# A change to a kernel

A Trainium2 kernel in Tile for eight cores. Each change is traced through the code before it is run; then its result is given, and at the end why.

## The inputs

From the reference program:

~~~python
kernel_name = 'mk_xattn_seq_d1_seqx_r2_e61799'
~~~

The reference program's inputs, by name, type and shape, before any split over the cores:

~~~text
x: bfloat16 [2, 2048, 576]
ctx_1152: bfloat16 [2, 128, 576]
L0_xattn_Wq: bfloat16 [576, 576]
L0_xattn_Wk: bfloat16 [576, 576]
L0_xattn_Wv: bfloat16 [576, 576]
L0_xattn_Wo: bfloat16 [576, 576]
L0_xattn_Wk_vip: bfloat16 [576, 576]
L0_xattn_Wv_vip: bfloat16 [576, 576]
L0_xattn_Wo_vip: bfloat16 [576, 576]
~~~

## The kernel

This version passes the check below.

~~~python
import numpy as np
import ml_dtypes
from concourse import bass, mybir
from concourse.libnrt import PhysicalAddress, get_dma_mask_from_physical, logical_to_physical_core_id
BF = mybir.dt.bfloat16
F32 = mybir.dt.float32
ALU = mybir.AluOpType
ACT = mybir.ActivationFunctionType
AX = mybir.AxisListType
ENG = mybir.EngineType
SHIFT = 60.0
LIMIT = 120.0
TS = [0, 128, 256, 384, 448]
SZ = [128, 128, 128, 128, 128]
def input_shard_spec():
    quad = ("core_b", "hbm")
    return {
        "x": ("core_a", quad, None),
        "ctx_1152": ("core_a", None, None),
        "L0_xattn_Wk": (quad, None),
        "L0_xattn_Wv": (quad, None),
        "L0_xattn_Wk_vip": (quad, None),
        "L0_xattn_Wv_vip": (quad, None),
        "L0_xattn_Wo_vip": (None, quad),
    }
def phys_of(arm, rank):
    lg = arm.logical - arm.logical % 8 + rank
    return PhysicalAddress.from_phys(logical_to_physical_core_id(lg, arm.node_id_4, trn_type="TRN2"))
def head_slot(h):
    if h < 12:
        return h // 3, h % 3
    return 4 + (h - 12) // 2, (h - 12) % 2
def kernel(tc, ins, outs):
    nc = tc.nc
    x, ctx = ins["x"], ins["ctx_1152"]
    wsl = [ins["L0_xattn_" + n] for n in ("Wk", "Wv", "Wk_vip", "Wv_vip")]
    wq, wo, wov = ins["L0_xattn_Wq"], ins["L0_xattn_Wo"], ins["L0_xattn_Wo_vip"]
    out = outs[0]
    NT = 4
    bf = ml_dtypes.bfloat16
    cst = np.zeros((128, 464), np.float32)
    cst[:, 0:128] = np.eye(128)
    vc = np.zeros((128, 4, 48), np.float32)
    vc[:120, :, 36] = 1
    vc[120:, :, 37] = 1
    for k in range(8):
        vc[120 + k, :, 38 + k] = 1
    cst[:, 128:320] = vc.reshape(128, 192)
    cst[:120, 320] = 1
    cst[:36, 321] = 1
    cst[36:72, 322] = 1
    cst[:, 323] = 1
    for h in range(16):
        j, i = head_slot(h)
        cst[36 * i:36 * i + 36, 324 + 16 * j + h] = 1
    c_cst = nc.inline_tensor(cst.astype(bf), name="c_cst")
    ind = np.zeros((6, 6, 3, 128), np.float32)
    for i in range(3):
        ind[2 * i, :, i, :120] = 1
        ind[2 * i + 1, :, i, 120:] = 1
    c_ind = nc.inline_tensor(ind.astype(bf), name="c_ind")
    with tc.sbuf_pool(name="sb", bufs=1) as sb, tc.sbuf_pool(name="wk", bufs=2) as wk, \
            tc.psum_pool(name="ps", bufs=6) as ps, tc.psum_pool(name="ps2", bufs=1) as ps2:
        cst_sb = sb.tile([128, 464], BF, name="cst_sb")
        ident = cst_sb[:, 0:128]
        mask = sb.tile([128, 3], F32, name="mask")
        w_sb = sb.tile([72, 4, 2, 576], BF, name="w_sb")
        wo_sb = sb.tile([96, 6, 576], BF, name="wo_sb")
        wov_sb = sb.tile([96, 6, 144], BF, name="wov_sb")
        x_all = sb.tile([128, NT, 576], BF, name="x_all")
        warm = sb.tile([128, 512], BF, name="warm")
        ctx_sb = sb.tile([128, 576], BF, name="ctx_sb")
        wq_sb = sb.tile([96, 6, 576], BF, name="wq_sb")
        ctxT = sb.tile([128, 5, 128], BF, name="ctxT")
        wT = sb.tile([128, 5, 4, 144], BF, name="wT")
        wovT = sb.tile([72, 2, 576], BF, name="wovT")
        kT = sb.tile([72, 2, 128], BF, name="kT")
        v_src = sb.tile([128, 4, 48], BF, name="v_src")
        vvbd = sb.tile([72, 2, 128], BF, name="vvbd")
        vo_src = sb.tile([32, 576], BF, name="vo_src")
        K_bd = sb.tile([128, 6, 384], BF, name="K_bd")
        V_aug = sb.tile([128, 16, 48], BF, name="V_aug")
        VO = sb.tile([128, 576], BF, name="VO")
        wqT = sb.tile([128, 5, 576], BF, name="wqT")
        woT = sb.tile([128, 5, 576], BF, name="woT")
        xT = [sb.tile([128, 5, 256], BF, name=f"xT{h}") for h in range(2)]
        qT = [sb.tile([128, 2, 6, 128], BF, name=f"qT{h}") for h in range(2)]
        m_pad = sb.tile([128, 6, 128], BF, name="m_pad")
        every = [sb.tile([128, 8, 576], BF, name=f"every{i}") for i in range(NT)]
        xf = x[0]
        nc.vector.memset(warm[:], 0.0)
        nc.vector.memset(K_bd[:], 0.0)
        def load_w(n, eng):
            eng.dma_start(out=w_sb[:, n], in_=wsl[n].rearrange("(g p) d -> p g d", g=2))
        def load_x(h, eng):
            eng.dma_start(out=x_all[:, 2 * h:2 * h + 2, :], in_=xf[256 * h:256 * h + 256].rearrange("(i p) d -> p i d", p=128))
        nc.sync.dma_start(out=cst_sb[:], in_=c_cst[:])
        nc.scalar.dma_start(out=ctx_sb[:], in_=ctx[0])
        load_w(0, nc.sync)
        load_w(2, nc.scalar)
        load_w(1, nc.sync)
        load_w(3, nc.scalar)
        nc.sync.dma_start(out=wq_sb[:], in_=wq.rearrange("(a p) d -> p a d", p=96))
        load_x(0, nc.sync)
        load_x(1, nc.sync)
        nc.sync.dma_start(out=K_bd[108:114, :, :], in_=c_ind[:].rearrange("p j i k -> p j (i k)"))
        for h in range(2):
            nc.vector.memset(qT[h][64:128], 0.0)
        nc.vector.memset(ctxT[0:64, 4], 0.0)
        nc.vector.memset(wqT[0:64, 4], 0.0)
        nc.gpsimd.memset(vvbd[:], 0.0)
        nc.gpsimd.memset(woT[0:64, 4], 0.0)
        nc.gpsimd.tensor_copy(mask[:], cst_sb[:, 320:323])
        nc.gpsimd.tensor_copy(v_src[:].rearrange("p h d -> p (h d)"), cst_sb[:, 128:320])
        qsq = [sb.tile([128, 6, 256], BF, name=f"qsq{h}") for h in range(2)]
        ksq = sb.tile([72, 2, 128], BF, name="ksq")
        bias = sb.tile([128, 1], F32, name="bias")
        nc.gpsimd.memset(bias[:], -SHIFT)
        dummy = sb.tile([1, 1], F32, name="dummy")
        nc.vector.memset(dummy[:], 0.0)
        nc.scalar.activation(dummy[:], dummy[:], ACT.Exp)
        cnt = [0]
        def evac(dst, src):
            cnt[0] += 1
            if cnt[0] % 2:
                nc.vector.tensor_copy(dst, src)
            else:
                nc.scalar.copy(dst, src)
        alt = [0]
        def bank(shape, dt):
            alt[0] += 1
            return ps.tile(shape, dt, tag="t", name="bank")
        def q_one(h, j):
            e0 = 108 * j if j < 4 else 432 + 72 * (j - 4)
            ne = 108 if j < 4 else 72
            qp = ps.tile([128, 2, 128], F32, tag="t", name="qp")
            for t in range(5):
                nc.tensor.matmul(qp[0:ne], wqT[:, t, e0:e0 + ne], xT[h][:, t, :], start=t == 0, stop=t == 4)
            nc.scalar.copy(qT[h][0:ne, :, j, :], qp[0:ne])
        def q_sq(h, j):
            ne = 108 if j < 4 else 72
            nc.vector.tensor_tensor(qsq[h][0:ne, j, :].rearrange("p (i r) -> p i r", i=2), qT[h][0:ne, :, j, :], qT[h][0:ne, :, j, :], ALU.mult)
        def q_norm(h, qn):
            for i in range(2):
                for j in range(6):
                    ne = 108 if j < 4 else 72
                    nc.tensor.matmul(qn[:, i, :], qsq[h][0:ne, j, 128 * i:128 * i + 128], cst_sb[0:ne, 324 + 16 * j:340 + 16 * j],
                                     start=j == 0, stop=j == 5)
        def s_pair(i, jj):
            q = qT[i // 2][:, i % 2]
            mp = m_pad[:, :, 108:114].rearrange("p j (i t) -> p t j i", t=2)
            j0 = 2 * jj
            nb = 3 if j0 < 4 else 2
            nk = 36 * nb
            s = ps2.tile([128, 2, 512], F32, tag="s", name="s")
            for u in range(2):
                nc.tensor.matmul(s[:, u, 0:128 * nb], q[0:nk, j0 + u, :], K_bd[0:nk, j0 + u, 0:128 * nb], start=True, stop=True)
            sv = s[:, :, 0:128 * nb].rearrange("p j (i k) -> p j i k", k=128)
            nc.vector.tensor_reduce(mp[:, 0, j0:j0 + 2, 0:nb], sv[:, :, :, 0:120], AX.X, ALU.max, negate=True)
            nc.vector.tensor_reduce(mp[:, 1, j0:j0 + 2, 0:nb], sv[:, :, :, 120:128], AX.X, ALU.max, negate=True)
        def m_move(i):
            mt = ps.tile([128, 6, 128], BF, tag="t", name="mt")
            for j in range(6):
                nc.tensor.transpose(mt[:, j, :], m_pad[:, j, :], ident)
            q = qT[i // 2][96:128, i % 2]
            nc.vector.tensor_tensor(q, q, mt[96:128], ALU.add)
        def probs(i, g):
            q = qT[i // 2][:, i % 2]
            st = ps.tile([128, 4, 128], F32, tag="t", name="st")
            for u in range(4):
                j, b = head_slot(4 * g + u)
                nc.tensor.matmul(st[:, u, :], K_bd[0:114, j, 128 * b:128 * b + 128], q[0:114, j, :], start=True, stop=True)
            nc.scalar.activation(pT[i][:, 4 * g:4 * g + 4, :], st[:], ACT.Exp, bias=bias[:], scale=1.0 / 6.0)
        def pv_norm(i):
            oq = oqs[i]
            pv = ps2.tile([128, 2, 512], F32, tag="s", name="pv")
            pvv = pv[:, :, 0:368].rearrange("p g (h d) -> p g h d", h=8)
            for h in range(16):
                nc.tensor.matmul(pvv[:, h // 8, h % 8, :], pT[i][:, h, :], V_aug[:, h, 0:46], start=True, stop=True)
            r = wk.tile([128, 2, 8, 2], F32, name="r")
            nc.vector.reciprocal(r[:], pvv[:, :, :, 36:38])
            nc.vector.tensor_tensor(oq[:, 0:576].rearrange("p (g h d) -> p g h d", g=2, h=8), pvv[:, :, :, 0:36],
                                    r[:, :, :, 0:1].to_broadcast([128, 2, 8, 36]), ALU.mult)
            nc.vector.tensor_tensor(oq[:, 576:704].rearrange("p (g h d) -> p g h d", g=2, h=8), pvv[:, :, :, 38:46],
                                    r[:, :, :, 1:2].to_broadcast([128, 2, 8, 8]), ALU.mult)
        def o_trans(i):
            ot = ps.tile([128, 6, 128], BF, tag="t", name="ot")
            for t in range(6):
                c0 = TS[t] if t < 5 else 576
                nc.tensor.transpose(ot[:, t, :], oqs[i][:, c0:c0 + 128], ident)
            return ot
        def o_proj(i, n):
            op = ps.tile([128, 288], F32, tag="t", name="op")
            cs = slice(288 * n, 288 * n + 288)
            for t in range(6):
                rhs = woT[:, t, cs] if t < 5 else VO[:, cs]
                nc.tensor.matmul(op[:], oTs[i][:, t, :], rhs, start=t == 0, stop=t == 5)
            return op
        def o_add(i, n, op):
            cs = slice(288 * n, 288 * n + 288)
            nc.vector.tensor_tensor(every[i][:, 0, cs], op[:], x_all[:, i, cs], ALU.add)
        pT = [wk.tile([128, 16, 128], BF, name="pT") for i in range(NT)]
        oqs = [wk.tile([128, 704], BF, name="oq") for i in range(NT)]
        oTs = [wk.tile([128, 6, 128], BF, name="oT") for i in range(NT)]
        def keep_warm(n):
            wp = ps.tile([128, 512], F32, tag="t", name="wp")
            for k in range(n):
                nc.tensor.matmul(wp[:], warm[:, 0:128], warm[:], start=True, stop=True)
        def x_trans(i):
            pt = ps.tile([128, 5, 128], BF, tag="t", name="xt")
            for t in range(5):
                nc.tensor.transpose(pt[:, t, :], x_all[:, i, TS[t]:TS[t] + 128], ident)
            (nc.vector.tensor_copy if i % 2 else nc.scalar.copy)(xT[i // 2][:, :, 128 * (i % 2):128 * (i % 2) + 128], pt[:])
        def sq_trans(dst, src, t):
            wt = ps.tile([128, 6, 96], BF, tag="t", name="wt")
            for a in range(6):
                nc.tensor.transpose(wt[:, a, :], src[:, a, TS[t]:TS[t] + 128], ident[0:96, 0:96])
            p0 = 64 if t == 4 else 0
            (nc.scalar.copy if t % 2 else nc.vector.tensor_copy)(dst[p0:128, t], wt[p0:128].rearrange("p a e -> p (a e)"))
        def wo_trans(t):
            sq_trans(woT, wo_sb, t)
        def w_trans(n):
            pt = ps.tile([128, 5, 144], BF, tag="t", name="pt")
            for t in range(5):
                for g in range(2):
                    nc.tensor.transpose(pt[:, t, 72 * g:72 * g + 72], w_sb[:, n, g, TS[t]:TS[t] + 128], ident[0:72, 0:72])
            evac(wT[:, 0:3, n], pt[:, 0:3])
            evac(wT[:, 3:5, n], pt[:, 3:5])
        def wov_trans():
            for g in range(2):
                pt = ps.tile([72, 576], BF, tag="t", name="pt")
                for a in range(6):
                    nc.tensor.transpose(pt[:, 96 * a:96 * a + 96], wov_sb[:, a, 72 * g:72 * g + 72], ident[0:96, 0:96])
                nc.vector.tensor_copy(wovT[:, g], pt[:])
        def vo_mult():
            for n in range(2):
                vop = ps.tile([128, 288], F32, tag="t", name="vop")
                for g in range(2):
                    nc.tensor.matmul(vop[:], vvbd[:, g, :], wovT[:, g, 288 * n:288 * n + 288], start=g == 0, stop=g == 1)
                nc.scalar.copy(vo_src[:, 288 * n:288 * n + 288], vop[0:32, :])
        with tc.manual_schedule(engines={ENG.PE, ENG.DVE, ENG.Activation}):
            keep_warm(7)
            pt = ps.tile([128, 5, 128], BF, tag="t", name="ct")
            for t in range(5):
                nc.tensor.transpose(pt[:, t, :], ctx_sb[:, TS[t]:TS[t] + 128], ident)
            nc.vector.tensor_copy(ctxT[:, 0:4], pt[:, 0:4])
            nc.scalar.copy(ctxT[64:128, 4], pt[64:128, 4])
            w_trans(0)
            w_trans(2)
            w_trans(1)
            w_trans(3)
            kp = ps.tile([72, 2, 128], F32, tag="t", name="kp")
            for g in range(2):
                for t in range(5):
                    nc.tensor.matmul(kp[:, g, 0:120], wT[:, t, 0, 72 * g:72 * g + 72], ctxT[:, t, 0:120], start=t == 0, stop=t == 4)
                for t in range(5):
                    nc.tensor.matmul(kp[:, g, 120:128], wT[:, t, 2, 72 * g:72 * g + 72], ctxT[:, t, 120:128], start=t == 0, stop=t == 4)
            ksum = wk.tile([72, 2, 2, 1], F32, name="ksum")
            groups = [slice(0, 120), slice(120, 128)]
            for a, gs in enumerate(groups):
                nc.vector.tensor_reduce(ksum[:, :, a, :], kp[:, :, gs], AX.X, ALU.add)
            for a, gs in enumerate(groups):
                n = gs.stop - gs.start
                nc.vector.scalar_tensor_tensor(kT[:, :, gs], ksum[:, :, a, :].to_broadcast([72, 2, n]), -1.0 / n, kp[:, :, gs], ALU.mult, ALU.add)
            nc.vector.tensor_tensor(ksq[:], kT[:], kT[:], ALU.mult)
            vp = ps.tile([128, 144], F32, tag="t", name="vp")
            for t in range(5):
                nc.tensor.matmul(vp[:], ctxT[:, t, :], wT[:, t, 1, :], start=t == 0, stop=t == 4)
            nc.vector.tensor_scalar(v_src[:, :, 0:36], vp[:].rearrange("p (h d) -> p h d", h=4), mask[:, 0:1], None, ALU.mult)
            vvp = ps.tile([72, 2, 8], F32, tag="t", name="vvp")
            for g in range(2):
                for t in range(5):
                    nc.tensor.matmul(vvp[:, g, :], wT[:, t, 3, 72 * g:72 * g + 72], ctxT[:, t, 120:128], start=t == 0, stop=t == 4)
            for hh in range(2):
                for g in range(2):
                    c0 = 16 * g + 8 * hh
                    nc.vector.tensor_scalar(vvbd[:, g, c0:c0 + 8], vvp[:, g, :], mask[0:72, 1 + hh:2 + hh], None, ALU.mult)
            keep_warm(2)
            sq_trans(wqT, wq_sb, 0)
            sq_trans(wqT, wq_sb, 1)
            kn = ps.tile([128, 4, 128], F32, tag="t", name="kn")
            for h in range(4):
                nc.tensor.matmul(kn[:, h, :], cst_sb[0:72, 321 + h % 2:322 + h % 2].to_broadcast([72, 128]), ksq[:, h // 2, :], start=True, stop=True)
            nc.vector.tensor_reduce(v_src[:, :, 46:47], kn[:], AX.X, ALU.max)
            x_trans(0)
            sq_trans(wqT, wq_sb, 2)
            x_trans(1)
            sq_trans(wqT, wq_sb, 3)
            sq_trans(wqT, wq_sb, 4)
            for j in range(3):
                q_one(0, j)
            x_trans(2)
            x_trans(3)
            with tc.collective(replica_groups=[list(range(8))], shared_outs=[K_bd[:], V_aug[:]], sems=2) as cc:
                for arm in tc.SwitchCoreId([ENG.Pool], n=256):
                    c = arm.logical % 8
                    me = phys_of(arm, c)
                    tr = []
                    for o in range(4):
                        dst = phys_of(arm, c - c % 4 + (c + o) % 4)
                        cl = c % 4
                        to = dict(rid=dst.rid, pnc=dst.pnc)
                        pieces = []
                        for hh in range(4):
                            j, i = head_slot(4 * cl + hh)
                            pieces.append(([bass.Src(kT[36 * (hh % 2):36 * (hh % 2) + 36, hh // 2, :])],
                                           [bass.Dst(K_bd[36 * i:36 * i + 36, j, 128 * i:128 * i + 128], write_sem=cc.sems[0].sem, **to)]))
                        pieces.append(([bass.Src(v_src[:].rearrange("p h d -> p (h d)"))],
                                       [bass.Dst(V_aug[:, 4 * cl:4 * cl + 4, :].rearrange("p h d -> p (h d)"), write_sem=cc.sems[1].sem, **to)]))
                        tr.append(bass.RemoteDMATransfer(dma_engine_mask=0x1111 << o, pieces=pieces))
                    cc.remote_dma_fused(tr)
                cc.wait_inc(cc.sems[0], 16, acquire=[K_bd[:]])
                cc.wait_inc(cc.sems[1], 16, acquire=[V_aug[:]])
            nc.scalar.copy(wov_sb[0:1, 0, 0:1], K_bd[0:1, 0, 0:1])
            nc.sync.dma_start(out=wov_sb[:], in_=wov.rearrange("(a p) d -> p a d", p=96))
            nc.scalar.copy(wo_sb[0:1, 0, 0:1], K_bd[0:1, 0, 0:1])
            nc.sync.dma_start(out=wo_sb[:], in_=wo.rearrange("(a p) d -> p a d", p=96))
            for j in range(3, 6):
                q_one(0, j)
            for j in range(6):
                q_sq(0, j)
            def bound(h):
                qn = ps.tile([128, 2, 16], F32, tag="t", name="qn")
                q_norm(h, qn)
                big = wk.tile([128, 1], F32, name="big")
                qmx = wk.tile([128, 16], F32, name="qmx")
                over = wk.tile([128, 1], BF, name="over")
                nc.vector.tensor_reduce(qmx[:].rearrange("p (h o) -> p h o", o=1), qn[:].rearrange("p i h -> p h i"), AX.X, ALU.max)
                nc.vector.tensor_tensor(qmx[:], qmx[:], V_aug[:, :, 46], ALU.mult)
                nc.vector.tensor_reduce(big[:], qmx[:], AX.X, ALU.max)
                nc.vector.tensor_scalar(over[:], big[:], (6.0 * LIMIT) ** 2, None, ALU.is_gt)
                return over
            def count(over):
                flag = wk.tile([1, 1], mybir.dt.int32, name="flag")
                fp = ps.tile([1, 1], F32, tag="t", name="fp")
                nc.tensor.matmul(fp[:], over[:], cst_sb[:, 323:324], start=True, stop=True)
                nc.vector.tensor_copy(flag[:], fp[:])
                return flag
            def guard(h, flag):
                unsafe = nc.values_load(flag[:], engines=(ENG.PE, ENG.DVE, ENG.Activation), min_val=0, max_val=128)
                with tc.If(unsafe > 0):
                    nc.vector.memset(m_pad[:], 0.0)
                    for i in (2 * h, 2 * h + 1):
                        for jj in range(3):
                            s_pair(i, jj)
                        m_move(i)
            def o_move(i):
                nc.vector.tensor_copy(oTs[i][:], o_trans(i)[:])
            def o_half(i, n):
                o_add(i, n, o_proj(i, n))
            q_one(1, 0)
            over = bound(0)
            q_one(1, 1)
            q_one(1, 2)
            flag = count(over)
            q_one(1, 3)
            guard(0, flag)
            parts = [(i, 0, 576) for i in range(NT - 2)] + [(i, c, c + 288) for i in (NT - 2, NT - 1) for c in (0, 288)]
            with tc.collective(replica_groups=[list(range(8))], shared_outs=[VO[:]] + [e[:] for e in every], sems=1 + len(parts), stream="out") as cc:
                for g in range(4):
                    probs(0, g)
                wov_trans()
                wo_trans(0)
                vo_mult()
                for arm in tc.SwitchCoreId([ENG.Pool], n=256):
                    c = arm.logical % 8
                    tr = []
                    for o in range(4):
                        dst = phys_of(arm, c - c % 4 + (c + o) % 4)
                        cl = c % 4
                        tr.append(bass.RemoteDMATransfer(dma_engine_mask=0x1111 << o, pieces=[
                            ([bass.Src(vo_src[:])], [bass.Dst(VO[32 * cl:32 * cl + 32, :], rid=dst.rid, pnc=dst.pnc, write_sem=cc.sems[0].sem)])]))
                    cc.remote_dma_fused(tr)
                cc.wait_inc(cc.sems[0], 16, acquire=[VO[:]])
                pv_norm(0)
                wo_trans(1)
                wo_trans(2)
                for g in range(4):
                    probs(1, g)
                wo_trans(3)
                wo_trans(4)
                q_one(1, 4)
                q_one(1, 5)
                o_move(0)
                for j in range(6):
                    q_sq(1, j)
                o_half(0, 0)
                over = bound(1)
                pv_norm(1)
                flag = count(over)
                o_half(0, 1)
                guard(1, flag)
                for g in range(4):
                    probs(2, g)
                o_move(1)
                probs(3, 0)
                probs(3, 1)
                o_half(1, 0)
                pv_norm(2)
                probs(3, 2)
                probs(3, 3)
                o_half(1, 1)
                o_move(2)
                pv_norm(3)
                o_half(2, 0)
                o_half(2, 1)
                ot = o_trans(3)
                nc.vector.tensor_copy(oTs[3][:, 0:3], ot[:, 0:3])
                nc.scalar.copy(oTs[3][:, 3:6], ot[:, 3:6])
                o_half(3, 0)
                o_half(3, 1)
                for arm in tc.SwitchCoreId([ENG.Pool, ENG.SP], n=256):
                    r = arm.logical % 8
                    dst = phys_of(arm, 0)
                    me = phys_of(arm, r)
                    if r == 0:
                        cc.wait_entry_barrier(synchronizes=[e[:, 1:8] for e in every])
                        n = sum(bin(get_dma_mask_from_physical(phys_of(arm, rr).phys, dst.phys)).count("1") for rr in range(1, 8))
                        for k, (i, c0, c1) in enumerate(parts):
                            cc.wait_inc(cc.sems[1 + k], n, acquire=[every[i][:, 1:8, c0:c1]])
                            nc.sync.dma_start(out=out.rearrange("b (r i p) d -> i p (b r) d", r=4, i=NT, p=128)[i][:, :, c0:c1], in_=every[i][:, :, c0:c1])
                    else:
                        em = get_dma_mask_from_physical(me.phys, dst.phys)
                        for k, (i, c0, c1) in enumerate(parts):
                            cc.remote_dma(every[i][:, r, c0:c1], every[i][:, 0, c0:c1], remote_sem=cc.sems[1 + k], pid=dst.pnc,
                                          routing_id=dst.rid, dma_engine_mask=em)
~~~

## The check

Each version is built for the chip and then run in the instruction-level simulator with its race detector on. The run must end, and the outputs must be finite and agree with the reference within bounds. A version can fail by a data race, a semaphore race, a deadlock, NaN or inf, wrong values, a read of memory that it has not written, or a refusal by the build. The simulator fills memory that was never written with NaN and refuses most reads of bytes that still belong to an earlier tile. Tile gives a tile its slot at its first write; tiles of one tag take their slots in the order in which the code first writes them, while other ready work may be reordered; a deadlock over slots is found when the kernel is built.

## Change 1, to the kernel above

~~~diff
--- before.py
+++ after.py
@@ -113,6 +113,11 @@
         nc.gpsimd.tensor_copy(mask[:], cst_sb[:, 320:323])
         nc.gpsimd.tensor_copy(v_src[:].rearrange("p h d -> p (h d)"), cst_sb[:, 128:320])
         qsq = [sb.tile([128, 6, 256], BF, name=f"qsq{h}") for h in range(2)]
+        km_src = sb.tile([128, 4], F32, name="km_src")
+        km = sb.tile([128, 16], F32, name="km")
+        flag_src = sb.tile([1, 16], F32, name="flag_src")
+        flags = sb.tile([1, 8, 16], F32, name="flags")
+        nc.gpsimd.memset(flag_src[:], 0.0)
         ksq = sb.tile([72, 2, 128], BF, name="ksq")
         bias = sb.tile([128, 1], F32, name="bias")
         nc.gpsimd.memset(bias[:], -SHIFT)
@@ -144,7 +149,7 @@
             for i in range(2):
                 for j in range(6):
                     ne = 108 if j < 4 else 72
-                    nc.tensor.matmul(qn[:, i, :], qsq[h][0:ne, j, 128 * i:128 * i + 128], cst_sb[0:ne, 324 + 16 * j:340 + 16 * j],
+                    nc.tensor.matmul(qn[:, 2 * h + i, :], qsq[h][0:ne, j, 128 * i:128 * i + 128], cst_sb[0:ne, 324 + 16 * j:340 + 16 * j],
                                      start=j == 0, stop=j == 5)
         def s_pair(i, jj):
             q = qT[i // 2][:, i % 2]
@@ -278,15 +283,15 @@
             keep_warm(2)
             sq_trans(wqT, wq_sb, 0)
             sq_trans(wqT, wq_sb, 1)
-            kn = ps.tile([128, 4, 128], F32, tag="t", name="kn")
-            for h in range(4):
-                nc.tensor.matmul(kn[:, h, :], cst_sb[0:72, 321 + h % 2:322 + h % 2].to_broadcast([72, 128]), ksq[:, h // 2, :], start=True, stop=True)
-            nc.vector.tensor_reduce(v_src[:, :, 46:47], kn[:], AX.X, ALU.max)
             x_trans(0)
             sq_trans(wqT, wq_sb, 2)
             x_trans(1)
             sq_trans(wqT, wq_sb, 3)
             sq_trans(wqT, wq_sb, 4)
+            kn = ps.tile([128, 4, 128], F32, tag="t", name="kn")
+            for h in range(4):
+                nc.tensor.matmul(kn[:, h, :], cst_sb[0:72, 321 + h % 2:322 + h % 2].to_broadcast([72, 128]), ksq[:, h // 2, :], start=True, stop=True)
+            nc.vector.tensor_reduce(km_src[:].rearrange("p (h o) -> p h o", o=1), kn[:], AX.X, ALU.max)
             for j in range(3):
                 q_one(0, j)
             x_trans(2)
@@ -319,48 +324,55 @@
                 q_one(0, j)
             for j in range(6):
                 q_sq(0, j)
-            def bound(h):
-                qn = ps.tile([128, 2, 16], F32, tag="t", name="qn")
-                q_norm(h, qn)
+            def bound():
+                qn = ps.tile([128, 4, 16], F32, tag="t", name="qn")
+                q_norm(0, qn)
+                q_norm(1, qn)
+                return qn
+            def over_limit(qn):
                 big = wk.tile([128, 1], F32, name="big")
                 qmx = wk.tile([128, 16], F32, name="qmx")
                 over = wk.tile([128, 1], BF, name="over")
                 nc.vector.tensor_reduce(qmx[:].rearrange("p (h o) -> p h o", o=1), qn[:].rearrange("p i h -> p h i"), AX.X, ALU.max)
-                nc.vector.tensor_tensor(qmx[:], qmx[:], V_aug[:, :, 46], ALU.mult)
+                nc.vector.tensor_tensor(qmx[:], qmx[:], km[:], ALU.mult)
                 nc.vector.tensor_reduce(big[:], qmx[:], AX.X, ALU.max)
                 nc.vector.tensor_scalar(over[:], big[:], (6.0 * LIMIT) ** 2, None, ALU.is_gt)
                 return over
             def count(over):
-                flag = wk.tile([1, 1], mybir.dt.int32, name="flag")
                 fp = ps.tile([1, 1], F32, tag="t", name="fp")
                 nc.tensor.matmul(fp[:], over[:], cst_sb[:, 323:324], start=True, stop=True)
-                nc.vector.tensor_copy(flag[:], fp[:])
-                return flag
-            def guard(h, flag):
-                unsafe = nc.values_load(flag[:], engines=(ENG.PE, ENG.DVE, ENG.Activation), min_val=0, max_val=128)
-                with tc.If(unsafe > 0):
-                    nc.vector.memset(m_pad[:], 0.0)
-                    for i in (2 * h, 2 * h + 1):
-                        for jj in range(3):
-                            s_pair(i, jj)
-                        m_move(i)
+                nc.vector.tensor_copy(flag_src[:, 0:1], fp[:])
             def o_move(i):
                 nc.vector.tensor_copy(oTs[i][:], o_trans(i)[:])
             def o_half(i, n):
                 o_add(i, n, o_proj(i, n))
-            q_one(1, 0)
-            over = bound(0)
-            q_one(1, 1)
-            q_one(1, 2)
-            flag = count(over)
-            q_one(1, 3)
-            guard(0, flag)
+            def probs4(i):
+                for g in range(4):
+                    probs(i, g)
+            def gather(cc, parts, first):
+                for arm in tc.SwitchCoreId([ENG.Pool, ENG.SP], n=256):
+                    r = arm.logical % 8
+                    dst = phys_of(arm, 0)
+                    me = phys_of(arm, r)
+                    if r == 0:
+                        cc.wait_entry_barrier(synchronizes=[e[:, 1:8] for e in every])
+                        n = sum(bin(get_dma_mask_from_physical(phys_of(arm, rr).phys, dst.phys)).count("1") for rr in range(1, 8))
+                        for k, (i, c0, c1) in enumerate(parts):
+                            cc.wait_inc(cc.sems[first + k], n, acquire=[every[i][:, 1:8, c0:c1]])
+                            nc.sync.dma_start(out=out.rearrange("b (r i p) d -> i p (b r) d", r=4, i=NT, p=128)[i][:, :, c0:c1], in_=every[i][:, :, c0:c1])
+                    else:
+                        em = get_dma_mask_from_physical(me.phys, dst.phys)
+                        for k, (i, c0, c1) in enumerate(parts):
+                            cc.remote_dma(every[i][:, r, c0:c1], every[i][:, 0, c0:c1], remote_sem=cc.sems[first + k], pid=dst.pnc,
+                                          routing_id=dst.rid, dma_engine_mask=em)
             parts = [(i, 0, 576) for i in range(NT - 2)] + [(i, c, c + 288) for i in (NT - 2, NT - 1) for c in (0, 288)]
-            with tc.collective(replica_groups=[list(range(8))], shared_outs=[VO[:]] + [e[:] for e in every], sems=1 + len(parts), stream="out") as cc:
-                for g in range(4):
-                    probs(0, g)
+            with tc.collective(replica_groups=[list(range(8))], shared_outs=[VO[:], km[:], flags[:]] + [e[:] for e in every],
+                               sems=2 + len(parts), stream="out") as cc:
+                probs4(0)
+                q_one(1, 0)
+                q_one(1, 1)
                 wov_trans()
-                wo_trans(0)
+                q_one(1, 2)
                 vo_mult()
                 for arm in tc.SwitchCoreId([ENG.Pool], n=256):
                     c = arm.logical % 8
@@ -368,38 +380,38 @@
                     for o in range(4):
                         dst = phys_of(arm, c - c % 4 + (c + o) % 4)
                         cl = c % 4
+                        to = dict(rid=dst.rid, pnc=dst.pnc, write_sem=cc.sems[0].sem)
                         tr.append(bass.RemoteDMATransfer(dma_engine_mask=0x1111 << o, pieces=[
-                            ([bass.Src(vo_src[:])], [bass.Dst(VO[32 * cl:32 * cl + 32, :], rid=dst.rid, pnc=dst.pnc, write_sem=cc.sems[0].sem)])]))
+                            ([bass.Src(vo_src[:])], [bass.Dst(VO[32 * cl:32 * cl + 32, :], **to)]),
+                            ([bass.Src(km_src[:])], [bass.Dst(km[:, 4 * cl:4 * cl + 4], **to)])]))
                     cc.remote_dma_fused(tr)
-                cc.wait_inc(cc.sems[0], 16, acquire=[VO[:]])
+                cc.wait_inc(cc.sems[0], 16, acquire=[VO[:], km[:]])
                 pv_norm(0)
+                probs4(1)
+                wo_trans(0)
+                wo_trans(2)
+                o_move(0)
                 wo_trans(1)
-                wo_trans(2)
-                for g in range(4):
-                    probs(1, g)
                 wo_trans(3)
                 wo_trans(4)
-                q_one(1, 4)
-                q_one(1, 5)
-                o_move(0)
+                pv_norm(1)
+                for j in range(3, 6):
+                    q_one(1, j)
                 for j in range(6):
                     q_sq(1, j)
                 o_half(0, 0)
-                over = bound(1)
-                pv_norm(1)
-                flag = count(over)
+                probs4(2)
                 o_half(0, 1)
-                guard(1, flag)
-                for g in range(4):
-                    probs(2, g)
                 o_move(1)
-                probs(3, 0)
-                probs(3, 1)
+                qn = bound()
+                pv_norm(2)
+                over = over_limit(qn)
                 o_half(1, 0)
-                pv_norm(2)
-                probs(3, 2)
-                probs(3, 3)
+                probs4(3)
+                count(over)
                 o_half(1, 1)
+                cc.remote_dma_broadcast_einops(flags[:], flag_src[:], remote_sem=cc.sems[1], repeat="R p f -> S p R f")
+                cc.wait_inc(cc.sems[1], 16, acquire=[flags[:]])
                 o_move(2)
                 pv_norm(3)
                 o_half(2, 0)
@@ -409,18 +421,26 @@
                 nc.scalar.copy(oTs[3][:, 3:6], ot[:, 3:6])
                 o_half(3, 0)
                 o_half(3, 1)
-                for arm in tc.SwitchCoreId([ENG.Pool, ENG.SP], n=256):
-                    r = arm.logical % 8
-                    dst = phys_of(arm, 0)
-                    me = phys_of(arm, r)
-                    if r == 0:
-                        cc.wait_entry_barrier(synchronizes=[e[:, 1:8] for e in every])
-                        n = sum(bin(get_dma_mask_from_physical(phys_of(arm, rr).phys, dst.phys)).count("1") for rr in range(1, 8))
-                        for k, (i, c0, c1) in enumerate(parts):
-                            cc.wait_inc(cc.sems[1 + k], n, acquire=[every[i][:, 1:8, c0:c1]])
-                            nc.sync.dma_start(out=out.rearrange("b (r i p) d -> i p (b r) d", r=4, i=NT, p=128)[i][:, :, c0:c1], in_=every[i][:, :, c0:c1])
-                    else:
-                        em = get_dma_mask_from_physical(me.phys, dst.phys)
-                        for k, (i, c0, c1) in enumerate(parts):
-                            cc.remote_dma(every[i][:, r, c0:c1], every[i][:, 0, c0:c1], remote_sem=cc.sems[1 + k], pid=dst.pnc,
-                                          routing_id=dst.rid, dma_engine_mask=em)
+                gather(cc, parts, 2)
+            total = sb.tile([1, 1], F32, name="total")
+            flag = sb.tile([1, 1], mybir.dt.int32, name="flag")
+            nc.vector.tensor_reduce(total[:], flags[:, :, 0], AX.X, ALU.add)
+            nc.vector.tensor_copy(flag[:], total[:])
+            unsafe = nc.values_load(flag[:], min_val=0, max_val=1024)
+            with tc.If(unsafe > 0):
+                for i in range(NT):
+                    nc.vector.memset(m_pad[:], 0.0)
+                    for jj in range(3):
+                        s_pair(i, jj)
+                    m_move(i)
+                    pT[i] = wk.tile([128, 16, 128], BF, name="pT")
+                    oqs[i] = wk.tile([128, 704], BF, name="oq")
+                    oTs[i] = wk.tile([128, 6, 128], BF, name="oT")
+                    probs4(i)
+                    pv_norm(i)
+                    o_move(i)
+                    o_half(i, 0)
+                    o_half(i, 1)
+                whole = [(i, 0, 576) for i in range(NT)]
+                with tc.collective(replica_groups=[list(range(8))], shared_outs=[e[:] for e in every], sems=NT, stream="again") as cc:
+                    gather(cc, whole, 0)
~~~

### Trace

1. Hunks in order.
- New tiles `km_src` [128,4], `km` [128,16], `flag_src` [1,16], `flags` [1,8,16], all F32; a Pool memset of `flag_src`.
- `q_norm` writes `qn[:, 2 * h + i, :]`.
- The `kn` block moves after the `wqT` transposes and writes `km_src` instead of `v_src[:, :, 46:47]`.
- `bound` covers both halves with `qn` [128,4,16]; `over_limit` uses `km`; `count` writes `flag_src[:, 0:1]`; `guard` goes; `gather` becomes a function.
- The second collective gains `km` and `flags`, and `sems=2 + len(parts)`. The work is reordered; a km piece joins the VO transfers; a flag broadcast with a wait of 16 is added.
- After it: a sum, `values_load`, and an If that recomputes all four tiles and holds a collective "again".

2. Does `v_src` still have every byte written, now that column 46 loses its writer? `nc.gpsimd.tensor_copy(v_src[:]..., cst_sb[:, 128:320])` fills 4 x 48 = 192 columns, and `vc` holds 0 at 46 and 47. `V_aug[:, h, 0:46]` is all that `pv_norm` reads. No hole.

3. `kn` is 4 x 128 F32 = 2048 bytes, one bank. Its four matmuls each have `start=True`, on disjoint columns, and none accumulates later, so clearing the bank's bits harms nothing. The reduce gives 4 F32 per partition into `km_src`, the shape of its rearranged view [128,4,1].

4. `qn` is 4 x 16 x 4 = 256 bytes. The slices are h=0: 0 and 1; h=1: 2 and 3. Each runs j=0..5 to its end before the next `start`. By the Trainium skill's PSUM page, that `start` clears the bits of the whole bank but not the data; slice 0 is finished when slice 1 starts, so its sum stays. `over_limit` reduces `p h i` over i, four values, and multiplies by `km[:]` [128,16]. One F32 PSUM input is legal on the Vector engine, and `km` is in SBUF.

5. Who writes `km` before that? Core cl of each quad sends `km_src` to `km[:, 4 * cl:4 * cl + 4]`: columns 0-3, 4-7, 8-11, 12-15, all 16. Can `wait_inc(cc.sems[0], 16, ...)` be right with two pieces per transfer? In the first collective four K pieces share `cc.sems[0]` and the wait is also 16: four senders times a four-engine mask. The increments there count engines per transfer, not pieces, so two pieces again give 16. `acquire=[VO[:], km[:]]` covers the new read.

6. Semaphore indices: `parts` has 2 + 4 = 6 entries. `gather(cc, parts, 2)` uses 2..7 and `sems` is 8. VO and km use 0, flags uses 1. No index is shared between different waits.

7. Flag broadcast. `flag_src` is zeroed by Pool, then element 0 is written by Vector in `count`; Tile tracks both before the send. The pattern `"R p f -> S p R f"` places each sender R in `flags[p, R, f]`, 1 x 8 x 16, matching the tile. Does 16 equal the arrivals? Eight senders with two increments each would give it; the helper's body is not printed, so this count stays open. The wait acquires `flags[:]` before `flags[:, :, 0]`, eight elements, is reduced. If the helper left out the own row, that row would be NaN; the einops form names all R.

8. q rows. Before, `guard` could add into rows 108-113 of `qT` before `probs`. Now the first pass has them at 0 from `nc.vector.memset(qT[h][64:128], 0.0)`, with `q_one` writing rows 0:108 or 0:72. Under the limit, the old path made no addition either, so values agree. Could exp overflow first where the limit is exceeded? The exponent could then pass 60, and a large enough one would reach inf in the first pass. Whether the drawn inputs do so is not printed; the limit of 120 on a bound with centred keys suggests a rare fallback.

9. First-write order for the two-slot tags.
- `pT`: 0, 1, 2, 3. `probs4(2)` needs `pT[0]` free, after `pv_norm(0)`; `probs4(3)` needs `pv_norm(1)`. Both come earlier.
- `oq`: `pv_norm(2)` needs `o_move(0)`, `pv_norm(3)` needs `o_move(1)`. Both earlier.
- `oT`: `o_move(2)` needs `o_half(0, 1)`; the fourth needs `o_half(1, 1)`. Both earlier.
- `t`, six banks: `qn` is held across `pv_norm(2)`, which uses only tag `s`, and `over_limit` follows. `probs4(3)` then takes four banks that Activation drains.
No cycle over slots.

10. Moved reads. `q_one(1, 0..2)` needs `xT[1]`, written by `x_trans(2)` and `x_trans(3)` earlier. `q_one(1, 3..5)` precedes `q_sq(1, ...)`; `q_sq` precedes `bound`. `probs4(2)` needs all six j of half 1, done. `wo_trans` runs in the order 0, 2, 1, 3, 4, all before `o_half(0, 0)`. `vo_mult` follows `wov_trans`.

11. Does Pool block for ever between the flag wait and `gather`? Every core runs the same sequence: send flags, wait, then send tiles. The flags depend on `count`, which does not depend on `gather`; rank 0's arm waits for tiles that depend on no later act of rank 0. No cycle shows.

12. The If. `total` and `flag` are written before `values_load`; the maximum is 8 x 128 = 1024, as stated. With no engine list the load presumably serves Pool and SP too. All cores hold the same eight flags, so all take the same branch, and the collective inside is entered by all or none. New `pT`, `oq`, `oT` tiles replace the list entries that the helpers read; their predecessors are finished. `m_pad` is cleared for each i, and the `mt` add is on rows 96-127 of an already complete q. `every[i][:, 0]` is rewritten after the first gather's reads, with tracked dependencies, and the second gather has its own entry barrier. Whether the builder accepts a collective and a core switch inside an If does not show, and the Trainium skill does not say.

13. Space: the new tiles add 16 + 64 + 64 + 512 bytes per partition plus two scalars, before padding. `every` is 36,864 bytes and the rest are a few KiB each, far from the limit.

14. Weighing: no printed line yields a fault on the ordinary path. The riskiest new access is the read of `flags`, closed by `cc.wait_inc(cc.sems[1], 16, acquire=[flags[:]])`. Left open are the broadcast's count, the collective inside the If (a refusal), and inf on an over-limit input. A pass is the forecast.

Verdict before the run: it passes the check (chance of passing: 70 in 100).

### Result

The version passed the check.

## Why change 1 passed

A near version read memory that it had not written, or went out of bounds:

~~~text
concourse.bass_interp.WorkerFailure: Worker process crashed during simulation: 1 (exit code 1), 2 (exit code 1), 3 (exit code 1), 4 (exit code 1), 5 (exit code 1), 6 (exit code 1), 7 (exit code 1), 8 (exit code 1)
Worker 1 raised RuntimeError: Attempt to read data for psum tensor qn_1210 (id: 60) accessed memory that's potentially conflicting with
- st_1170 (line 174, id: 54)
(The other workers' errors are in this exception's `raised`, and on stderr.)
~~~

From that version to this one:

~~~diff
--- before.py
+++ after.py
@@ -150,5 +150,5 @@
                 for j in range(6):
                     ne = 108 if j < 4 else 72
-                    nc.tensor.matmul(qn[:, i, :], qsq[h][0:ne, j, 128 * i:128 * i + 128], cst_sb[0:ne, 324 + 16 * j:340 + 16 * j],
+                    nc.tensor.matmul(qn[:, 2 * h + i, :], qsq[h][0:ne, j, 128 * i:128 * i + 128], cst_sb[0:ne, 324 + 16 * j:340 + 16 * j],
                                      start=j == 0, stop=j == 5)
         def s_pair(i, jj):
~~~

The place most easily broken is `qn`, widened from [128, 2, 16] to [128, 4, 16] so that one reduce covers both halves. `over_limit` reads all of it: `qn[:].rearrange("p i h -> p h i")` takes four values per head. The tile comes from the six-bank tag "t", so its bank arrives with an earlier tile's bytes.

The line that keeps this right is `nc.tensor.matmul(qn[:, 2 * h + i, :], ...)`. `q_norm(0, qn)` writes slices 0 and 1, `q_norm(1, qn)` slices 2 and 3. All four are written before the read.

The near version differs only there: with `qn[:, i, :]` both calls write slices 0 and 1. Slices 2 and 3 are never written, so the reduce reads bytes of the bank's earlier tile. The message says so: a read of `qn_1210` met memory "potentially conflicting with" `st_1170`, a score tile from `probs` under the same tag; that it held the same bank just before is likely. The rule, that most reads of bytes that still belong to an earlier tile are refused, comes from the check's text, and the message shows one such read.

The near version also overwrote half 0's norms with half 1's.

Sharing one bank is sound because, by the PSUM page, `start` clears the bank's written bits and not its data, and each slice's sum over j ends before the next begins.

On a chip. No chip run of this version is shown, and a pass in the simulator leaves that open.

The trace in hindsight. The forecast was right. Step 4 decided it: it listed slices 0 and 1 for h=0, 2 and 3 for h=1, against a reduce over four values. The riskiest access was placed elsewhere, at `flags`.

Step 11 is false in "send flags, wait, then send tiles": `cc.wait_inc(cc.sems[1], 16, acquire=[flags[:]])` executes nothing and holds no engine by default; later accesses to `flags` wait. Its finding of no cycle stands.

Step 7's open count is settled: a `repeat=` push adds 2 per sender, and 8 senders give 16. Step 12's doubt is settled as to the build, which accepted the collective inside the If; no output shows that branch being taken. Steps 8 and 12 rest on guesses about the inputs and about `values_load` without an engine list.

To carry over. When a PSUM tile is widened so that one reduce covers several calls' results, list the slices each call writes and check that together they cover the whole range the reduce reads.
